# Deeper ring of split adjacency tiles in passes 4, 7 and 8, housed in the squares buffer, with squares now saved in passes 1 to 3 only

A Trainium2 kernel in raw Bass, reviewed for correctness before it was run.

## The reference

~~~python
import numpy as np
import jax
import jax.numpy as jnp
def _softmax(x, axis=-1):
    return jax.nn.softmax(x, axis=axis)
def _gelu(x):
    return jax.nn.gelu(x, approximate=True)
def _silu(x):
    return jax.nn.silu(x)
def _sigmoid(x):
    return jax.nn.sigmoid(x)
def _layernorm(x, axis=-1, eps=1e-05):
    m = jnp.mean(x, axis=axis, keepdims=True)
    v = jnp.var(x, axis=axis, keepdims=True)
    return (x - m) / jnp.sqrt(v + eps)
def _scatter_add(tgt, idx, src, axis=0):
    return tgt.at[idx].add(src)
def _segment_sum(src, seg, n):
    return jax.ops.segment_sum(src, seg, n)
kernel_name = 'mk_adj_resnorm_d4_adj_r2_1ef789'
def setup_inputs(seed: int=0):
    np.random.seed(seed)
    _w = jnp.asarray
    def _rec_inputs():
        import jax
        import jax.numpy as jnp
        _gk = jax.random.key(seed)
        x = -0.000929 + 1 * jax.random.normal(jax.random.fold_in(_gk, 1), (4096, 128), jnp.float32)
        _a = jax.random.bernoulli(jax.random.fold_in(_gk, 2), 0.00195312, (4096, 4096))
        _a = jnp.logical_or(_a, jnp.swapaxes(_a, -1, -2))
        _a = jnp.logical_or(_a, jnp.eye(4096, dtype=bool))
        _af = _a.astype(jnp.float32)
        _af = _af * jax.random.uniform(jax.random.fold_in(_gk, 3), (4096, 4096), jnp.float32, 0.05, 0.0598829)
        adj = _af
        return (x, adj)
    x, adj = _rec_inputs()
    def _L0_gnn_setup():
        import jax, jax.numpy as jnp
        import numpy as np
        N, F_DIM, H_DIM = (4096, 128, 128)
        def _gwnn_layer(features, wavelets, wavelets_inv, W, filt):
            xw = features @ W
            spec = wavelets_inv @ xw
            spec = filt[:, None] * spec
            return wavelets @ spec
        key = jax.random.key(seed)
        ks = jax.random.split(key, 7)
        inp = {'input': jax.random.normal(ks[0], (N, F_DIM), dtype=jnp.float32), 'wavelets': jax.random.normal(ks[1], (N, N), dtype=jnp.float32) / np.sqrt(N), 'wavelets_inv': jax.random.normal(ks[2], (N, N), dtype=jnp.float32) / np.sqrt(N), 'W1': jax.random.uniform(ks[3], (F_DIM, H_DIM), dtype=jnp.float32, minval=-np.sqrt(6.0 / (F_DIM + H_DIM)), maxval=np.sqrt(6.0 / (F_DIM + H_DIM))), 'f1': jax.random.uniform(ks[4], (N,), dtype=jnp.float32, minval=0.9, maxval=1.1), 'W2': jax.random.uniform(ks[5], (H_DIM, H_DIM), dtype=jnp.float32, minval=-np.sqrt(6.0 / (H_DIM + H_DIM)), maxval=np.sqrt(6.0 / (H_DIM + H_DIM))), 'f2': jax.random.uniform(ks[6], (N,), dtype=jnp.float32, minval=0.9, maxval=1.1)}
        return inp
    _L0_gnn_all = _L0_gnn_setup()
    _L0_gnn_in = {k: v for k, v in _L0_gnn_all.items() if k in ('W1', 'f1', 'W2', 'f2')}
    del _L0_gnn_all
    def _L1_gnn_setup():
        import jax, jax.numpy as jnp
        import numpy as np
        N = 8192
        F_IN = 128
        F_OUT = 128
        key = jax.random.key(seed)
        k1, k2, k3 = jax.random.split(key, 3)
        x = jax.random.normal(k1, (N, F_IN), dtype=jnp.float32)
        adj = jax.random.uniform(k2, (N, N), dtype=jnp.float32)
        stdv = 1.0 / np.sqrt(F_OUT)
        w = jax.random.uniform(k3, (2 * F_IN, F_OUT), dtype=jnp.float32, minval=-stdv, maxval=stdv)
        return {'input': x, 'adj': adj, 'weight': w}
    _L1_gnn_all = _L1_gnn_setup()
    _L1_gnn_in = {k: v for k, v in _L1_gnn_all.items() if k in ('weight',)}
    del _L1_gnn_all
    def _L2_gnn_setup():
        import jax, jax.numpy as jnp
        import numpy as np
        import math
        N = 4096
        D_IN = 128
        H = 128
        GATE_TEMPERATURE = 1.0
        LN_EPS = 1e-05
        key = jax.random.key(seed)
        ks = jax.random.split(key, 10)
        s_msg = 1.0 / math.sqrt(D_IN)
        s_gate = 1.0 / math.sqrt(H)
        s_upd = 1.0 / math.sqrt(D_IN + H)
        return {'node_features': jax.random.normal(ks[0], (N, D_IN), dtype=jnp.float32), 'adj_matrix': jax.random.uniform(ks[1], (N, N), dtype=jnp.float32), 'recency_prior': jax.random.uniform(ks[2], (N, N), dtype=jnp.float32), 'W_msg': jax.random.uniform(ks[3], (D_IN, H), jnp.float32, -s_msg, s_msg), 'b_msg': jax.random.uniform(ks[4], (H,), jnp.float32, -s_msg, s_msg), 'W_q': jax.random.uniform(ks[5], (H, H), jnp.float32, -s_gate, s_gate), 'W_k': jax.random.uniform(ks[6], (H, H), jnp.float32, -s_gate, s_gate), 'gate_bias': jnp.float32(-1.0), 'W_upd': jax.random.uniform(ks[7], (D_IN + H, H), jnp.float32, -s_upd, s_upd), 'b_upd': jax.random.uniform(ks[8], (H,), jnp.float32, -s_upd, s_upd), 'ln_gamma': jnp.ones((H,), jnp.float32), 'ln_beta': jnp.zeros((H,), jnp.float32)}
    _L2_gnn_all = _L2_gnn_setup()
    _L2_gnn_in = {k: v for k, v in _L2_gnn_all.items() if k in ('W_msg', 'b_msg', 'W_q', 'W_k', 'gate_bias', 'W_upd', 'b_upd', 'ln_gamma', 'ln_beta')}
    del _L2_gnn_all
    def _L3_gnn_setup():
        import jax, jax.numpy as jnp
        import numpy as np
        N = 8192
        U = 128
        AVG_DEGREE = 32
        key = jax.random.key(seed)
        kx, ka, kw = jax.random.split(key, 3)
        x = jax.random.normal(kx, (N, U), dtype=jnp.float32)
        adj = (jax.random.uniform(ka, (N, N)) < AVG_DEGREE / N).astype(jnp.float32)
        W = jax.random.normal(kw, (U, U), dtype=jnp.float32) * 0.05
        b = jnp.zeros((U,), dtype=jnp.float32)
        return {'x': x, 'adj': adj, 'W': W, 'b': b}
    _L3_gnn_all = _L3_gnn_setup()
    _L3_gnn_in = {k: v for k, v in _L3_gnn_all.items() if k in ('W', 'b')}
    del _L3_gnn_all
    return {'x': x, 'adj': adj, 'L0_gnn_W1': _L0_gnn_in['W1'], 'L0_gnn_f1': _L0_gnn_in['f1'], 'L0_gnn_W2': _L0_gnn_in['W2'], 'L0_gnn_f2': _L0_gnn_in['f2'], 'L1_gnn_weight': _L1_gnn_in['weight'], 'L2_gnn_W_msg': _L2_gnn_in['W_msg'], 'L2_gnn_b_msg': _L2_gnn_in['b_msg'], 'L2_gnn_W_q': _L2_gnn_in['W_q'], 'L2_gnn_W_k': _L2_gnn_in['W_k'], 'L2_gnn_gate_bias': _L2_gnn_in['gate_bias'], 'L2_gnn_W_upd': _L2_gnn_in['W_upd'], 'L2_gnn_b_upd': _L2_gnn_in['b_upd'], 'L2_gnn_ln_gamma': _L2_gnn_in['ln_gamma'], 'L2_gnn_ln_beta': _L2_gnn_in['ln_beta'], 'L3_gnn_W': _L3_gnn_in['W'], 'L3_gnn_b': _L3_gnn_in['b']}
def reference(x, adj, L0_gnn_W1, L0_gnn_f1, L0_gnn_W2, L0_gnn_f2, L1_gnn_weight, L2_gnn_W_msg, L2_gnn_b_msg, L2_gnn_W_q, L2_gnn_W_k, L2_gnn_gate_bias, L2_gnn_W_upd, L2_gnn_b_upd, L2_gnn_ln_gamma, L2_gnn_ln_beta, L3_gnn_W, L3_gnn_b):
    import jax
    import jax.numpy as jnp
    def _L0_gnn_ref(input, wavelets, wavelets_inv, W1, f1, W2, f2):
        import jax, jax.numpy as jnp
        import numpy as np
        N, F_DIM, H_DIM = (4096, 128, 128)
        def _gwnn_layer(features, wavelets, wavelets_inv, W, filt):
            xw = features @ W
            spec = wavelets_inv @ xw
            spec = filt[:, None] * spec
            return wavelets @ spec
        h1 = jax.nn.relu(_gwnn_layer(input, wavelets, wavelets_inv, W1, f1))
        out = _gwnn_layer(h1, wavelets, wavelets_inv, W2, f2)
        return out
    def _L1_gnn_ref(input, adj, weight):
        import jax, jax.numpy as jnp
        import numpy as np
        N = 8192
        F_IN = 128
        F_OUT = 128
        support = adj @ input
        h = jnp.concatenate([input, support], axis=1)
        return h @ weight
    def _L2_gnn_ref(node_features, adj_matrix, recency_prior, W_msg, b_msg, W_q, W_k, gate_bias, W_upd, b_upd, ln_gamma, ln_beta):
        import jax, jax.numpy as jnp
        import numpy as np
        import math
        N = 4096
        D_IN = 128
        H = 128
        GATE_TEMPERATURE = 1.0
        LN_EPS = 1e-05
        messages = node_features @ W_msg + b_msg
        q = messages @ W_q
        k = messages @ W_k
        scale = math.sqrt(H) * max(GATE_TEMPERATURE, 1e-06)
        logits = q @ k.T / scale + gate_bias
        probs = jax.nn.sigmoid(logits)
        gates_masked = probs * adj_matrix * recency_prior
        aggregated = gates_masked @ messages
        updated = jnp.concatenate([node_features, aggregated], axis=1) @ W_upd + b_upd
        updated = jax.nn.relu(updated)
        mu = jnp.mean(updated, axis=-1, keepdims=True)
        var = jnp.var(updated, axis=-1, keepdims=True)
        out = (updated - mu) * jax.lax.rsqrt(var + LN_EPS) * ln_gamma + ln_beta
        return out
    def _L3_gnn_ref(x, adj, W, b):
        import jax, jax.numpy as jnp
        import numpy as np
        N = 8192
        U = 128
        AVG_DEGREE = 32
        adj = jax.lax.stop_gradient(adj)
        neigh1 = adj @ x
        x1 = jax.nn.swish(neigh1 @ W + b)
        neigh2 = adj @ x1
        x2 = jax.nn.swish(neigh2 @ W + b)
        return x2
    x = _layernorm(x + _L0_gnn_ref(x, adj, adj, L0_gnn_W1, L0_gnn_f1, L0_gnn_W2, L0_gnn_f2), axis=-1)
    x = _layernorm(x + _L1_gnn_ref(x, adj, L1_gnn_weight), axis=-1)
    x = _layernorm(x + _L2_gnn_ref(x, adj, adj, L2_gnn_W_msg, L2_gnn_b_msg, L2_gnn_W_q, L2_gnn_W_k, L2_gnn_gate_bias, L2_gnn_W_upd, L2_gnn_b_upd, L2_gnn_ln_gamma, L2_gnn_ln_beta), axis=-1)
    x = _layernorm(x + _L3_gnn_ref(x, adj, L3_gnn_W, L3_gnn_b), axis=-1)
    return x
_drawn_inputs = setup_inputs
def setup_inputs(seed=0):
    import zlib
    import numpy as np
    out = dict(_drawn_inputs(seed))
    spreads = {'L2_gnn_ln_gamma': (1.0, 0.2), 'L2_gnn_ln_beta': (0.0, 0.1), 'L3_gnn_b': (0.0, 0.1)}
    factors = {'L0_gnn_W1': 4.282,
     'L0_gnn_f1': 200.0,
     'L0_gnn_f2': 200.0,
     'L2_gnn_W_msg': 8.0,
     'L2_gnn_b_msg': 200.0,
     'L2_gnn_W_q': 38.594,
     'L2_gnn_W_k': 8.0,
     'L3_gnn_W': 3.314}
    for name, (base, spread) in spreads.items():
        noise = np.random.default_rng([zlib.crc32(name.encode()), seed]).standard_normal(out[name].shape)
        drawn = base * np.exp(spread * noise) if base else spread * noise
        out[name] = jnp.asarray(drawn.astype(out[name].dtype))
    for name, factor in factors.items():
        out[name] = (out[name] * factor).astype(out[name].dtype)
    return out
~~~

## The kernel before

This version passed the check below.

Parts that the change does not touch are left out, as marked.

~~~python
from collections import namedtuple
from contextlib import ExitStack
import concourse.bass as bass
from concourse import mybir
P = 128
N = 4096
F = 128
NB = N // P
CH = 1024
NC = N // CH
CB = CH // P
SJ = 2
STEPS = NB // SJ
LOADS = 5
RING = 4
BANK = 512
HALVES = CH // BANK
HB = CB // HALVES
PASSES = 8
GATED = 6
AHEAD = 4
LONE_LOGITS = 5
A_EXP = 10
G_EXP = 12
Y_EXP = [3, -2, 0, -5, 5, 2, 5, 5]
Q_EXP, K_EXP = -3, 4
LN_EPS = 1e-5
RSQRT_GUESS = 0x5F3759DF
G_RING = 4
NEWTON = 3
ALU = mybir.AluOpType
ACT = mybir.ActivationFunctionType
AX = mybir.AxisListType.X
F32 = mybir.dt.float32
F16 = mybir.dt.float16
UP, DOWN = [0, 1, 2, 3], [3, 2, 1, 0]
ORDER = {0: UP, 1: UP, 2: DOWN, 3: UP, 4: DOWN, 5: UP, 6: UP, 7: UP, 8: DOWN}
WHOLE = (1, 7)
HALF = (2, 3, 4, 5, 8)
AHEAD_OF = (1, 2, 3, 4, 7)
LATE = (4,)
SAVED_IN = {(2, 0): 1, (3, 0): 1, (3, 1): 1, (2, 3): 2, (1, 3): 2, (0, 3): 2, (0, 2): 2, (1, 0): 3, (2, 1): 3,
            (3, 2): 3, (1, 2): 4, (0, 1): 4, (3, 3): 3, (2, 2): 3, (1, 1): 4, (0, 0): 4}
SQUARE_SLOTS = 4
GATED_ORDER = {0: [1, 2, 0, 3], 1: [0, 2, 3, 1], 2: [0, 1, 3, 2], 3: [0, 1, 2, 3]}
PER_CHUNK = {
    "rows": {0: 1, 1: 1, 2: 1, 3: 1, 4: 2, 5: 5, 6: 1, 7: 2, 8: 2},
    "x_T": {4: 1, 5: 1},
    "relu_z": {2: 1},
    "val": {1: 1, 3: 1, 4: 1, 5: 1, 6: 1},
    "nonlin": {6: 1, 7: 1, 8: 1},
    "swished": {7: 1, 8: 1},
    "resid": {6: 1, 8: 1},
    "ln": {4: 1, 5: 1, 6: 2, 8: 1},
    "msg": {5: 1},
    "qk": {5: 2},
}
def nth(stage, p, k, run=0):
    per = PER_CHUNK[stage]
    return NC * sum(n for q, n in per.items() if q < p) + per[p] * k + run + 1
OWN, BOTH, TAIL = "own", "own and next, step by step", "own, then next"
GROUP = STEPS // NC
Block = namedtuple("Block", "p k i j mode")
def blocks_of(p):
    o = ORDER[p]
    both, last = (BOTH, TAIL) if p in AHEAD_OF else (OWN, OWN)
    if p == GATED:
        at = [(k, j, OWN) for k in range(NC) for j in GATED_ORDER[k]]
    elif p in WHOLE:
        at = [(0, 0, OWN), (0, 1, OWN), (0, 2, OWN), (1, 1, OWN), (0, 3, OWN), (1, 2, OWN), (1, 3, OWN), (1, 0, both),
              (2, 2, OWN), (2, 3, OWN), (2, 0, both), (2, 1, both), (3, 3, OWN), (3, 0, both), (3, 1, both),
              (3, 2, last)]
    else:
        at = [(1, 1, OWN), (0, 0, OWN), (1, 0, OWN if p in LATE else last), (2, 2, OWN), (2, 0, both), (2, 1, both),
              (3, 3, OWN), (3, 0, both), (3, 1, both), (3, 2, last)]
        if p - 1 in LATE:
            at.insert(3, (2, 3, OWN))
    return [Block(p, k, o[k], o[j], mode) for k, j, mode in at]
Step = namedtuple("Step", "n p k i j0")
Unit = namedtuple("Unit", "step use s first last")
def plan():
    steps, units = [], []
    for p in range(1, PASSES + 1):
        for b in blocks_of(p):
            group = [Step(len(steps) + t, p, b.k, b.i, (b.j * GROUP + t) * SJ) for t in range(GROUP)]
            steps += group
            if p == GATED:
                units += [(st, "own", s) for st in group for s in range(SJ)]
            elif b.mode == BOTH:
                units += [(st, use, None) for st in group for use in ("own", "next")]
            else:
                units += [(st, "own", None) for st in group]
                if b.mode == TAIL:
                    units += [(st, "next", None) for st in group]
    key = [(st.p, st.k, use) for st, use, _ in units]
    first, last = {}, {}
    for n, x in enumerate(key):
        first.setdefault(x, n)
        last[x] = n
    return steps, [Unit(st, use, s, first[x] == n, last[x] == n) for n, ((st, use, s), x) in enumerate(zip(units, key))]
STREAM, UNITS = plan()
FIRST_USE, LAST_USE, SUM_DONE = {}, {}, {}
for _n, _u in enumerate(UNITS):
    FIRST_USE.setdefault(_u.step.n, _n)
    LAST_USE[_u.step.n] = _n
    SUM_DONE[_u.step.p, _u.step.k, _u.use] = _n
PLAIN_BEFORE = [sum(st.p != GATED for st in STREAM[:n]) for n in range(len(STREAM) + 1)]
GATED_FROM = PLAIN_BEFORE.index(PLAIN_BEFORE[-1] - sum(st.p > GATED for st in STREAM))
SQUARED = [st.n for st in STREAM if SAVED_IN.get((st.i, st.j0 * P // CH)) == st.p]
SQUARED_BEFORE = [sum(n < m for n in SQUARED) for m in range(len(STREAM) + 1)]
SAVED = sorted((p, k) for p, k, use in SUM_DONE if use == "next")
LAST_GATED = 10 + GATED
LENGTH = {0: 1, 1: 4, 2: 3, 3: 3, 4: 7, 5: 10, 6: 23, 7: 4, 8: 9, LAST_GATED: 14}
def timing(p, k):
    return LAST_GATED if (p, k) == (GATED, NC - 1) else p
def epilogues():
    out = [(0, k, k) for k in range(NC)]
    for p in range(1, PASSES + 1):
        for k in range(NC):
            q, kk, before = out[-1]
            out.append((p, k, max(SUM_DONE[p, k, "own"] + 1, before + LENGTH[timing(q, kk)])))
    return out[:-1]
EPILOGUES = epilogues()
def epilogue_by_unit():
    at = {}
    for p, k in SAVED:
        at.setdefault(SUM_DONE[p, k, "next"] + 1, []).append((p, k, "save"))
    for p, k, start in EPILOGUES:
        for t in range(LENGTH[timing(p, k)] + 1):
            at.setdefault(start + t, []).append((p, k, t))
    return at
DUE_AT = epilogue_by_unit()
THE_END = max(DUE_AT)
def build(nc, adj, x, xt, W1, f1, W2, f2, Wcat, W_msg, b_msg, W_qT, W_kT, gate_bias, W_upd, b_upd, ln_g,
          ln_b, W3, b3, out):
    with ExitStack() as ctx:
        def sb(name, shape, dt=F32):
            return ctx.enter_context(nc.sbuf_tensor(name, shape, dt))
        def sem(name):
            return ctx.enter_context(nc.semaphore(name))
        a_ring = sb("a_ring", [P, LOADS, SJ, CH])
        a_hi = sb("a_hi", [P, RING, SJ, CH], F16)
        a_lo = sb("a_lo", [P, RING, SJ, CH], F16)
        y_hi = sb("y_hi", [P, 2, N], F16)
        y_lo = sb("y_lo", [P, 2, N], F16)
        x_rows = sb("x_rows", [P, NB, F])
        x_T = sb("x_T", [P, N])
        squares = sb("squares", [P, SQUARE_SLOTS, SJ * CH])
        qT_hi, qT_lo, kT_hi, kT_lo = [squares[:, t, :].bitcast(F16) for t in range(SQUARE_SLOTS)]
        gates = sb("gates", [P, G_RING, CH])
        z_T = sb("z_T", [P, CH])
        val = sb("val", [P, CB, F])
        tmp = sb("tmp", [P, CB, F])
        tmp_T = tmp[:, :, :].rearrange("p b f -> p (b f)")
        xn = sb("xn", [P, CB, F])
        xn_T = xn[:, :, :].rearrange("p b f -> p (b f)")
        bn = sb("bn", [P, CB, 6])
        moments = sb("moments", [P, CB, 2])
        stats = sb("stats", [P, 3, CB])
        ident = sb("ident", [P, P])
        w1, w2, w3 = sb("w1", [P, F]), sb("w2", [P, F]), sb("w3", [P, F])
        wcat, wupd = sb("wcat", [P, 2, F]), sb("wupd", [P, 2, F])
        wmsg, w_qk = sb("wmsg", [P, F]), sb("w_qk", [P, F])
        wqT, wkT = tmp[:, 0, :], tmp[:, 1, :]
        f1c, f2c = sb("f1c", [P, NB]), sb("f2c", [P, NB])
        bmsg, gbias, b3c = sb("bmsg", [P, 1]), sb("gbias", [P, 1]), sb("b3c", [P, 1])
        bupd, gam, bet = sb("bupd", [P, F]), sb("gam", [P, F]), sb("bet", [P, F])
        acc = ctx.enter_context(nc.psum_tensor("acc", [P, 2, CH], F32))
        spare = ctx.enter_context(nc.psum_tensor("spare", [P, CH], F32))
        rows = ctx.enter_context(nc.psum_tensor("rows", [P, CB, F], F32))
# ... lines 171 to 174 left out
        s_id0, s_id = sem("ident_zero"), sem("ident_ready")
        s_ahi, s_alo, s_unit = sem("a_hi_ready"), sem("a_lo_ready"), sem("unit_multiplied")
        s_lg, s_pr = sem("logits_ready"), sem("probs_ready")
        s_save = sem("squares_to_save")
        s_stored = [sem(f"squares_stored{i}") for i in range(SQUARE_SLOTS)]
        s_g, s_glo = sem("gates_ready"), sem("g_lo_ready")
        s_ghi = sem("g_hi_ready")
        s_rows, s_xT = sem("rows_written"), sem("x_T_saved")
        s_zt, s_val, s_nl, s_sw = sem("z_T_ready"), sem("val_ready"), sem("nonlinearity_done"), sem("swish_done")
# ... lines 184 to 192 left out
        saved_squares = nc.dram_tensor("saved_squares", (NC, STEPS, P, SJ, CH), F32, kind="Internal").ap()
# ... lines 194 to 199 left out
        SMALL = 16 * len(small)
# ... lines 201 to 206 left out
        def normalised(p, k, run=0):
            return xn[:, :, :] if p == GATED and run == 0 else x_chunk(p, k)
        def x_chunk(p, k):
            i = ORDER[p][k]
            return x_rows[:, i * CB:(i + 1) * CB, :]
        def x_T_chunk(p, k):
            i = ORDER[p][k]
            return x_T[:, i * CH:(i + 1) * CH]
        def y_chunk(y, p, k):
            i = ORDER[p][k]
            return y[:, p % 2, i * CH:(i + 1) * CH]
        def flat(v):
            return v.rearrange("p b f -> p (b f)")
        def y_ready(p, j):
            return NC * p + ORDER[p].index(j) + 1
        def epilogue(stages, since, until):
            for n in range(since, until + 1):
                for p, k, t in DUE_AT.get(n, []):
                    for stage in stages.get(timing(p, k), {}).get(t, []):
                        stage(p, k)
            return max(since, until + 1)
        def freed(st):
            return LAST_USE[st.n - RING] + 1 if st.n >= RING else 0
        def loaded(st):
            return a_ring[:, st.n % LOADS, :, :]
        def slot(t, st):
            return t[:, st.n % RING, :, :]
        def half(v, h):
            return v[:, h * HB:(h + 1) * HB, :]
        def half_T(v, h):
            return v[:, h * BANK:(h + 1) * BANK]
        def last(stage, n):
            return nth(stage, PASSES, NC - 1) - 1 + n
        def part(i):
            return gates[:, i, :]
        def gated_index(st, s):
            return (st.n - GATED_FROM) * SJ + s
        def square_slot(st):
            return SQUARED_BEFORE[st.n] % SQUARE_SLOTS
        def slot_free(u):
            before = STREAM[GATED_FROM + u // SJ - RING]
            return LAST_USE[before.n] + 1 - (SJ - 1 - u % SJ if before.p == GATED else 0)
        def in_idle_sums(u):
            return u % NB >= LONE_LOGITS and (u - LONE_LOGITS) % 2 == 0
        def logits_of(u):
            return acc[:, (u // NB + 1) % 2, :] if in_idle_sums(u) else spare[:, :]
        def logits_before(u):
            v = u - 1
            while v >= 0 and in_idle_sums(v) != in_idle_sums(u):
                v -= 1
            return v if in_idle_sums(u) is False or v // NB == u // NB else -1
        def takes_over(p, k):
            return (p - 1, NC - 1 - k) in SAVED
        def back(p):
            return 2.0 ** -((G_EXP if p == GATED else A_EXP) + Y_EXP[p - 1])
        def buffers_free(eng, p, k):
            if p == PASSES and k:
                eng.wait_ge(s_ln, nth("ln", p, k - 1))
            else:
                eng.wait_ge(s_y, NC * p + k)
            if p in (4, 5) and (p, k) != (4, 0):
                q, kk = (p, k - 1) if k else (p - 1, NC - 1)
                eng.wait_ge(s_xT, nth("x_T", q, kk))
# ... lines 270 to 275 left out
        def _(sp):
            def load(st):
                if st.n >= LOADS:
                    before = STREAM[st.n - LOADS]
                    if before.p == GATED:
                        sp.wait_ge(s_g, gated_index(before, SJ - 1) + 1)
                    else:
                        sp.wait_ge(s_alo, PLAIN_BEFORE[before.n] + 1)
                        if before.n in SQUARED:
                            sp.wait_ge(s_save, SQUARED_BEFORE[before.n] + 1)
                source = adj
                if st.p == GATED:
                    source = saved_squares
                    if st.n == GATED_FROM:
                        for t in range(SQUARE_SLOTS):
                            sp.wait_ge(s_stored[t], 16 * len(SQUARED) // SQUARE_SLOTS)
                sp.dma_start(loaded(st), source[st.i, st.j0 // SJ]).then_inc(s_a[st.n % LOADS], 16)
                if st.n >= LOADS and before.n in SQUARED:
                    sp.dma_start(saved_squares[before.i, before.j0 // SJ],
                                 squares[:, square_slot(before), :].rearrange("p (s c) -> p s c", s=SJ)
                                 ).then_inc(s_stored[square_slot(before)], 16)
            for ic in range(NC):
                sp.dma_start(x_T[:, ic * CH:(ic + 1) * CH], xt[:, ic * CH:(ic + 1) * CH]).then_inc(s_xt[ic], 16)
# ... lines 299 to 308 left out
        def _(pe):
# ... lines 310 to 363 left out
            def message_rows(p, k):
                pe.wait_ge(s_qk, nth("qk", p, k, 1))
                transposes(lambda b: blk(tmp_T, b))
            stages = {
                0: {0: [project]},
                1: {2: [project, query_key_weights]},
                2: {2: [project]},
                3: {1: [project]},
                4: {1: [project], 7: [x_transposes]},
                5: {1: [project], 5: [x_transposes], 6: [messages], 7: [queries], 9: [message_rows]},
                6: {3: [project]},
                7: {1: [project], 3: [swished_rows]},
                8: {2: [project], 3: [swished_rows]},
                LAST_GATED: {1: [project]},
            }
            at = 0
            def product(unit, s, halves=range(HALVES)):
                st = unit.step
                y_pass = st.p - 1 if unit.use == "own" else st.p
                sums = acc[:, st.k % 2, :] if unit.use == "own" else spare[:, :]
                j = st.j0 + s
                begins = unit.first and s == (unit.s or 0)
                ends = unit.last and s == SJ - 1
                for t, (y, a) in enumerate([(y_hi, a_hi), (y_hi, a_lo), (y_lo, a_hi)]):
                    for h in halves:
                        mm = pe.matmul(sums[:, h * BANK:(h + 1) * BANK], blk(y[:, y_pass % 2, :], j),
                                       slot(a, st)[:, s, h * BANK:(h + 1) * BANK],
                                       start=(begins and t == 0), stop=(ends and t == 2))
                return mm
            def logit(u):
                st = STREAM[GATED_FROM + u // SJ]
                j = st.j0 + u % SJ
                before = logits_before(u)
                if before >= 0:
                    pe.wait_ge(s_pr, before + 1)
                if u % NB == LONE_LOGITS:
                    pe.wait_ge(s_zt, NC * (GATED - 1) + st.k)
                if j % CB == 0 and st.k == 0:
                    pe.wait_ge(s_qk, nth("qk", 5, ORDER[5].index(j // CB), 1 if u == 0 else 0))
                if u % NB == 0 and st.k:
                    pe.wait_ge(s_qk, nth("qk", 5, ORDER[5].index(st.i), 1))
                for t, (k, q) in enumerate([(kT_hi, qT_hi), (kT_hi, qT_lo), (kT_lo, qT_hi)]):
                    for h in range(HALVES):
                        mm = pe.matmul(logits_of(u)[:, h * BANK:(h + 1) * BANK], blk(k, j),
                                       q[:, st.i * CH + h * BANK:st.i * CH + (h + 1) * BANK],
                                       start=(t == 0), stop=(t == 2))
                mm.then_inc(s_lg, 1)
            pe.wait_ge(s_w1, 16)
            for n, unit in enumerate(UNITS[:-GROUP]):
                at = epilogue(stages, at, n)
                if 0 <= n - FIRST_USE[GATED_FROM] + AHEAD < NB * NC:
                    logit(n - FIRST_USE[GATED_FROM] + AHEAD)
# ... lines 416 to 419 left out
                elif FIRST_USE[st.n] == n:
                    pe.wait_ge(s_alo, PLAIN_BEFORE[st.n] + 1)
                if unit.first and unit.use == "own" and (st.p, st.k) not in ((1, 0), (1, 1)):
                    pe.wait_ge(s_zt, NC * (st.p - 1) + st.k - 1)
                if unit.first and unit.use == "next" and not SAVED.index((st.p, st.k)):
                    pe.wait_ge(s_wqk, 1)
                if unit.first and unit.use == "next" and SAVED.index((st.p, st.k)):
                    pe.wait_ge(s_saved, SAVED.index((st.p, st.k)))
                if st.j0 % CB == 0 and not unit.s:
                    pe.wait_ge(s_y, y_ready(st.p - 1 if unit.use == "own" else st.p, st.j0 // CB))
                for s in range(SJ) if unit.s is None else [unit.s]:
                    mm = product(unit, s)
                mm.then_inc(s_unit, 1)
            epilogue(stages, at, THE_END)
            def half_step(t, h):
                unit = UNITS[t - GROUP]
# ... lines 436 to 440 left out
            def project_half(h):
                pe.wait_ge(s_zt, NC * PASSES - 1 + h + 1)
                pe.matmul(half_T(flat(rows[:, :, :]), h), w3[:], half_T(z_T, h), start=True,
                          stop=True).then_inc(s_rows, 1)
# ... lines 445 to 459 left out
        def _(act):
            act.dma_start(w1[:], W1).then_inc(s_w1, 16)
            def evacuate(p, k):
                if not takes_over(p, k):
                    act.wait_ge(s_unit, SUM_DONE[p, k, "own"] + 1)
                    buffers_free(act, p, k)
                    act.activation(z_T[:, :], acc[:, k % 2, :], ACT.Copy, scale=back(p)).then_inc(s_zt, 1)
            def save_sums(p, k):
                i = ORDER[p][k]
                act.wait_ge(s_unit, SUM_DONE[p, k, "next"] + 1)
                act.wait_ge(s_zt, NC * (p - 1) + k + 1)
                act.activation(part(i), spare[:, :], ACT.Copy, scale=back(p + 1)).then_inc(s_saved, 1)
            def relu_z(p, k):
                act.wait_ge(s_zt, NC * (p - 1) + k + 1)
                act.activation(z_T[:, :], z_T[:, :], ACT.Relu).then_inc(s_zrelu, 1)
            def y_high(p, k):
# ... lines 476 to 479 left out
                else:
                    act.wait_ge(s_ln, nth("ln", p, k, PER_CHUNK["ln"][p] - 1))
                act.activation(y_chunk(y_hi, p, k), y_source(p, k), ACT.Copy, scale=2.0 ** Y_EXP[p]).then_inc(s_yhi, 1)
            def save_x_T(p, k):
                act.wait_ge(s_rows, nth("rows", p, k, 1))
                act.activation(x_T_chunk(p, k), flat(rows[:, :, :]), ACT.Copy).then_inc(s_xT, 1)
            def save_m_T(p, k):
                act.wait_ge(s_rows, nth("rows", p, k, 2))
                act.activation(tmp_T, flat(rows[:, :, :]), ACT.Identity, bias=bmsg[:, 0:1]).then_inc(s_msg, 1)
            def save_w_qk(p, k):
                if k == 0:
                    act.wait_ge(s_wqk_product, 1)
                    act.activation(w_qk[:], spare[:, :F], ACT.Copy).then_inc(s_wqk, 1)
            def qk_high(run, dst, exp):
                def go(p, k):
                    i = ORDER[p][k]
                    if k == 0 and not run:
                        for t in range(SQUARE_SLOTS):
                            act.wait_ge(s_stored[t], 16 * len(SQUARED) // SQUARE_SLOTS)
                    if run:
                        act.wait_ge(s_rows, nth("rows", p, k, 3))
                    else:
                        act.wait_ge(s_msg, nth("msg", p, k))
                    act.activation(dst[:, i * CH:(i + 1) * CH], flat(rows[:, :, :]) if run else tmp_T, ACT.Copy,
                                   scale=2.0 ** exp).then_inc(s_qkhi, 1)
                return go
            def relu(p, k):
                act.wait_ge(s_val, nth("val", p, k))
                act.activation(val[:, :, :], val[:, :, :], ACT.Relu).then_inc(s_nl, 1)
            def sigmoid(p, k):
                act.wait_ge(s_rows, nth("rows", p, k))
                act.activation(tmp_T, flat(rows[:, :, :]), ACT.Sigmoid, bias=b3c[:, 0:1]).then_inc(s_nl, 1)
            stages = {
                0: {0: [y_high]},
                1: {0: [evacuate], 1: [save_w_qk], 2: [y_high]},
                2: {0: [evacuate, relu_z], 2: [y_high]},
                3: {0: [evacuate], 2: [y_high]},
                4: {0: [evacuate], 5: [y_high], 7: [save_x_T]},
                5: {0: [evacuate], 5: [save_x_T], 6: [save_m_T], 7: [qk_high(0, kT_hi, K_EXP)],
                    8: [qk_high(1, qT_hi, Q_EXP)], 9: [y_high]},
                6: {1: [evacuate], 6: [relu], 23: [y_high]},
                7: {0: [evacuate], 2: [sigmoid], 3: [y_high]},
                8: {0: [evacuate], 2: [sigmoid]},
                LAST_GATED: {0: [evacuate], 3: [relu], 14: [y_high]},
            }
            for p in AHEAD_OF:
                stages[p]["save"] = [save_sums]
            at = 0
            def split_high(st):
                act.wait_ge(s_a[st.n % LOADS], 16 * (st.n // LOADS + 1))
                if st.n >= RING:
                    act.wait_ge(s_unit, freed(st))
                act.activation(slot(a_hi, st), loaded(st), ACT.Copy, scale=2.0 ** A_EXP).then_inc(s_ahi, 1)
                if st.n in SQUARED:
                    n = SQUARED_BEFORE[st.n]
                    if n >= SQUARE_SLOTS:
                        act.wait_ge(s_stored[square_slot(st)], 16 * (n // SQUARE_SLOTS))
                    act.activation(squares[:, square_slot(st), :].rearrange("p (s c) -> p s c", s=SJ), loaded(st),
                                   ACT.Square).then_inc(s_save, 1)
            def gate_high(u):
                st = STREAM[GATED_FROM + u // SJ]
                act.wait_ge(s_g, u + 1)
                act.wait_ge(s_unit, slot_free(u))
                act.activation(slot(a_hi, st)[:, u % SJ, :], gates[:, u % G_RING, :], ACT.Copy).then_inc(s_ghi, 1)
            for st in STREAM:
                if st.p != GATED:
                    at = epilogue(stages, at, freed(st))
                    split_high(st)
                    continue
                for s in range(SJ):
                    u = gated_index(st, s)
                    at = epilogue(stages, at, FIRST_USE[st.n] + s - AHEAD + 1)
                    act.wait_ge(s_lg, u + 1)
                    if u >= G_RING:
                        act.wait_ge(s_glo, u - G_RING + 1)
                    elif u == 0:
                        act.wait_ge(s_zt, NC * (GATED - 1) - 1)
                    act.activation(gates[:, u % G_RING, :], logits_of(u), ACT.Sigmoid, bias=gbias[:, 0:1],
                                   scale=2.0 ** -(Q_EXP + K_EXP) * F ** -0.5).then_inc(s_pr, 1)
                    if u >= 1:
                        gate_high(u - 1)
                    if u == NB * NC - 1:
                        gate_high(u)
            epilogue(stages, at, THE_END)
            for h in range(HALVES):
                act.wait_ge(s_half, h + 1)
                if h == 0:
                    buffers_free(act, PASSES, NC - 1)
                act.activation(half_T(z_T, h), half_T(acc[:, (NC - 1) % 2, :], h), ACT.Copy,
                               scale=back(PASSES)).then_inc(s_zt, 1)
                act.wait_ge(s_rows, last("rows", 1 if h == 0 else 3))
                act.activation(half_T(tmp_T, h), half_T(flat(rows[:, :, :]), h), ACT.Sigmoid,
                               bias=b3c[:, 0:1]).then_inc(s_nl, 1)
        @block.vector
        def _(dve):
            def take_over(p, k):
                if takes_over(p, k):
# ... lines 577 to 580 left out
                    dve.scalar_tensor_tensor(out=z_T[:, :], in0=acc[:, k % 2, :], scalar=back(p), in1=part(i),
                                             op0=ALU.mult, op1=ALU.add).then_inc(s_zt, 1)
            def y_low(p, k):
                dve.wait_ge(s_yhi, NC * p + k + 1)
                dve.scalar_tensor_tensor(out=y_chunk(y_lo, p, k), in0=y_source(p, k), scalar=2.0 ** Y_EXP[p],
                                         in1=y_chunk(y_hi, p, k), op0=ALU.mult, op1=ALU.subtract).then_inc(s_y, 1)
            def values(p, k):
                i = ORDER[p][k]
                dve.wait_ge(s_rows, nth("rows", p, k))
                if p == 1 and k == 0:
                    dve.wait_ge(s_small, SMALL)
                if p == 4 and k == 0:
# ... lines 593 to 600 left out
            def swish(p, k):
                dve.wait_ge(s_nl, nth("nonlin", p, k))
                dve.scalar_tensor_tensor(out=xn_T, in0=flat(rows[:, :, :]), scalar=b3c[:, 0:1], in1=tmp_T, op0=ALU.add,
                                         op1=ALU.mult).then_inc(s_sw, 1)
            def residual(p, k):
                if p == GATED:
# ... lines 607 to 610 left out
                dve.tensor_tensor(val[:, :, :], update[:, :, :], x_chunk(p, k), ALU.add).then_inc(s_res, 1)
            def moments_of(blocks, before):
                for b in blocks:
                    dve.bn_stats(bn[:, b, :], val[:, b, :]).then_inc(s_bn, 1)
                dve.wait_ge(s_bn, before + len(blocks))
                for b in blocks:
                    dve.bn_aggr(moments[:, b, :], bn[:, b, :]).then_inc(s_moments, 1)
            def rstd_of(blocks, moments_done, n):
# ... lines 619 to 627 left out
                for step in range(NEWTON):
                    done = 3 * (NEWTON * (n - 1) + step)
                    if step:
                        dve.wait_ge(s_newton, done)
                    dve.tensor_tensor(t, r, r, ALU.mult).then_inc(s_newton, 1)
                    dve.wait_ge(s_newton, done + 1)
                    dve.scalar_tensor_tensor(out=t, in0=t, scalar=-0.5, in1=var, op0=ALU.mult,
                                             op1=ALU.mult).then_inc(s_newton, 1)
                    dve.wait_ge(s_newton, done + 2)
                    dve.scalar_tensor_tensor(out=r, in0=t, scalar=1.5, in1=r, op0=ALU.add,
                                             op1=ALU.mult).then_inc(s_newton, 1)
            def ln_moments(run, ready, stage):
                def go(p, k):
# ... lines 641 to 648 left out
            def normalise_blocks(blocks, dst, n):
                dve.wait_ge(s_newton, 3 * NEWTON * n)
                for b in blocks:
                    op = dve.tensor_scalar(dst(b), val[:, b, :], moments[:, b, 0:1], stats[:, 1, b:b + 1], ALU.subtract,
                                           ALU.mult)
                op.then_inc(s_ln, 1)
            def normalise(run):
# ... lines 656 to 658 left out
            def normalise_affine(p, k):
                n = nth("ln", p, k, 0)
                dve.wait_ge(s_newton, 3 * NEWTON * n)
                for b in range(CB):
                    dve.scalar_tensor_tensor(out=xn[:, b, :], in0=val[:, b, :], scalar=moments[:, b, 0:1], in1=gam[:, :],
                                             op0=ALU.subtract, op1=ALU.mult).then_inc(s_scaled, 1)
                for b in range(CB):
                    dve.wait_ge(s_scaled, CB * (nth("resid", p, k) - 1) + b + 1)
                    op = dve.scalar_tensor_tensor(out=xn[:, b, :], in0=xn[:, b, :], scalar=stats[:, 1, b:b + 1],
                                                  in1=bet[:, :], op0=ALU.mult, op1=ALU.add)
                op.then_inc(s_ln, 1)
            def qk_low(run, hi, lo, exp):
                def go(p, k):
                    i = ORDER[p][k]
                    dve.wait_ge(s_qkhi, nth("qk", p, k, run))
                    dve.scalar_tensor_tensor(out=lo[:, i * CH:(i + 1) * CH],
                                             in0=flat(rows[:, :, :]) if run else tmp_T, scalar=2.0 ** exp,
                                             in1=hi[:, i * CH:(i + 1) * CH], op0=ALU.mult,
                                             op1=ALU.subtract).then_inc(s_qk, 1)
                return go
            stages = {
                0: {0: [y_low]},
                1: {0: [take_over], 1: [values], 2: [y_low]},
                2: {0: [take_over], 2: [y_low]},
                3: {0: [take_over], 1: [values], 2: [y_low]},
                4: {0: [take_over], 1: [values, ln_moments(0, s_val, "val"), ln_rstd(0), normalise(0)], 5: [y_low]},
                5: {0: [take_over], 1: [values], 2: [ln_moments(0, s_val, "val"), ln_rstd(0), normalise(0)],
                    7: [qk_low(0, kT_hi, kT_lo, K_EXP)], 8: [qk_low(1, qT_hi, qT_lo, Q_EXP)], 9: [y_low]},
                6: {5: [values], 8: [ln_moments(0, s_nl, "nonlin")], 10: [ln_rstd(0)], 12: [normalise_affine],
                    15: [residual], 17: [ln_moments(1, s_res, "resid")], 20: [ln_rstd(1)], 21: [normalise(1)],
                    23: [y_low]},
                7: {2: [swish], 3: [y_low]},
                8: {0: [take_over], 2: [swish], 4: [residual], 5: [ln_moments(0, s_res, "resid")], 6: [ln_rstd(0), normalise(0)]},
                LAST_GATED: {2: [values], 4: [ln_moments(0, s_nl, "nonlin")], 5: [ln_rstd(0)], 6: [normalise_affine],
                    8: [residual], 10: [ln_moments(1, s_res, "resid")], 11: [ln_rstd(1), normalise(1)], 14: [y_low]},
            }
            at = 0
            def split_low(st):
                dve.wait_ge(s_ahi, PLAIN_BEFORE[st.n] + 1)
                dve.scalar_tensor_tensor(out=slot(a_lo, st).rearrange("p s c -> p (s c)"),
                                         in0=loaded(st).rearrange("p s c -> p (s c)"), scalar=2.0 ** A_EXP,
                                         in1=slot(a_hi, st).rearrange("p s c -> p (s c)"), op0=ALU.mult,
                                         op1=ALU.subtract).then_inc(s_alo, 1)
            def gate_low(u):
                st = STREAM[GATED_FROM + u // SJ]
                dve.wait_ge(s_ghi, u + 1)
                dve.tensor_tensor(slot(a_lo, st)[:, u % SJ, :], gates[:, u % G_RING, :], slot(a_hi, st)[:, u % SJ, :],
                                  ALU.subtract).then_inc(s_glo, 1)
            for st in STREAM:
                if st.p != GATED:
                    at = epilogue(stages, at, freed(st))
                    split_low(st)
                    continue
                for s in range(SJ):
                    u = gated_index(st, s)
                    at = epilogue(stages, at, FIRST_USE[st.n] + s - AHEAD + 1)
                    dve.wait_ge(s_pr, u + 1)
                    dve.wait_ge(s_a[st.n % LOADS], 16 * (st.n // LOADS + 1))
                    dve.scalar_tensor_tensor(out=gates[:, u % G_RING, :], in0=gates[:, u % G_RING, :],
                                             scalar=2.0 ** G_EXP, in1=loaded(st)[:, s, :], op0=ALU.mult,
                                             op1=ALU.mult).then_inc(s_g, 1)
                    if u >= 1:
                        gate_low(u - 1)
                    if u == NB * NC - 1:
                        gate_low(u)
            epilogue(stages, at, THE_END)
            def swish_half(h):
                dve.wait_ge(s_nl, last("nonlin", h + 1))
                dve.scalar_tensor_tensor(out=half_T(xn_T, h), in0=half_T(flat(rows[:, :, :]), h), scalar=b3c[:, 0:1],
                                         in1=half_T(tmp_T, h), op0=ALU.add, op1=ALU.mult).then_inc(s_sw, 1)
            def moments_half(h):
                dve.wait_ge(s_rows, last("rows", 2 if h == 0 else 4))
                dve.tensor_tensor(half(val, h), half(rows, h), half(x_chunk(PASSES, NC - 1), h),
                                  ALU.add).then_inc(s_res, 1)
                dve.wait_ge(s_res, last("resid", h + 1))
# ... lines 734 to 736 left out
            def normalise_half(h):
                first = ORDER[PASSES][NC - 1] * CB
                normalise_blocks(range(h * HB, (h + 1) * HB), lambda b: x_rows[:, first + b, :], last("ln", h + 1))
            swish_half(0)
# ... lines 741 to 748 left out
        def _(pool):
# ... lines 750 to 758 left out
            at = 0
            pool.wait_ge(s_alo, RING)
            for dst, src in small:
                pool.dma_start(dst, src).then_inc(s_small, 16)
# ... lines 763 to 765 left out
def kernel(**inputs):
# ... lines 767 to 790 left out
    for name, a in laid_out.items():
        arrays[f"{name}_dram"] = a
        args[name] = nc.dram_tensor(f"{name}_dram", a.shape, mybir.dt.from_np(a.dtype), kind="ExternalInput").ap()
    args["out"] = nc.dram_tensor("out_dram", (P, NB, F), F32, kind="ExternalOutput").ap()
# ... lines 795 to 798 left out
~~~

## The change

The change lets ACT and DVE split adjacency tiles further ahead of the tensor engine in passes 4, 7 and 8. It gives those passes eight fp16 high/low slots: the four of `a_hi`/`a_lo` and four more cut from `squares`, which is idle in those passes. `SAVED_IN` is redrawn so that every squared block is stored by the end of pass 3. `freed` now follows the previous user of the same slot, and a new `placed` with `LEAD = 6` decides where epilogue work falls among the splits.

~~~diff
--- before.py
+++ after.py
@@ -38,11 +38,14 @@
 WHOLE = (1, 7)
 HALF = (2, 3, 4, 5, 8)
 AHEAD_OF = (1, 2, 3, 4, 7)
 LATE = (4,)
-SAVED_IN = {(2, 0): 1, (3, 0): 1, (3, 1): 1, (2, 3): 2, (1, 3): 2, (0, 3): 2, (0, 2): 2, (1, 0): 3, (2, 1): 3,
-            (3, 2): 3, (1, 2): 4, (0, 1): 4, (3, 3): 3, (2, 2): 3, (1, 1): 4, (0, 0): 4}
+SAVED_IN = {(1, 0): 1, (2, 0): 1, (2, 1): 1, (3, 0): 1, (3, 1): 1, (3, 2): 1, (2, 3): 2, (1, 3): 2, (1, 2): 2,
+            (0, 3): 2, (0, 2): 2, (0, 1): 2, (0, 0): 3, (1, 1): 3, (2, 2): 3, (3, 3): 3}
 SQUARE_SLOTS = 4
+DEEP = (4, 7, 8)
+DEEP_RING = RING + SQUARE_SLOTS
+LEAD = 6
 GATED_ORDER = {0: [1, 2, 0, 3], 1: [0, 2, 3, 1], 2: [0, 1, 3, 2], 3: [0, 1, 2, 3]}
 PER_CHUNK = {
     "rows": {0: 1, 1: 1, 2: 1, 3: 1, 4: 2, 5: 5, 6: 1, 7: 2, 8: 2},
     "x_T": {4: 1, 5: 1},
@@ -107,8 +110,15 @@
 PLAIN_BEFORE = [sum(st.p != GATED for st in STREAM[:n]) for n in range(len(STREAM) + 1)]
 GATED_FROM = PLAIN_BEFORE.index(PLAIN_BEFORE[-1] - sum(st.p > GATED for st in STREAM))
 SQUARED = [st.n for st in STREAM if SAVED_IN.get((st.i, st.j0 * P // CH)) == st.p]
 SQUARED_BEFORE = [sum(n < m for n in SQUARED) for m in range(len(STREAM) + 1)]
+PASS_FIRST = {p: next(st.n for st in STREAM if st.p == p) for p in range(1, PASSES + 1)}
+def slot_number(st):
+    return (st.n - PASS_FIRST[min(st.p, 7)]) % DEEP_RING if st.p in DEEP else st.n % RING
+BEFORE_IN_SLOT, _user = {}, {}
+for _st in STREAM:
+    BEFORE_IN_SLOT[_st.n] = _user.get(slot_number(_st))
+    _user[slot_number(_st)] = _st.n
 SAVED = sorted((p, k) for p, k, use in SUM_DONE if use == "next")
 LAST_GATED = 10 + GATED
 LENGTH = {0: 1, 1: 4, 2: 3, 3: 3, 4: 7, 5: 10, 6: 23, 7: 4, 8: 9, LAST_GATED: 14}
 def timing(p, k):
@@ -145,8 +155,9 @@
         y_lo = sb("y_lo", [P, 2, N], F16)
         x_rows = sb("x_rows", [P, NB, F])
         x_T = sb("x_T", [P, N])
         squares = sb("squares", [P, SQUARE_SLOTS, SJ * CH])
+        deep = [squares[:, t, :].bitcast(F16).rearrange("p (v s c) -> p v s c", v=2, s=SJ) for t in range(SQUARE_SLOTS)]
         qT_hi, qT_lo, kT_hi, kT_lo = [squares[:, t, :].bitcast(F16) for t in range(SQUARE_SLOTS)]
         gates = sb("gates", [P, G_RING, CH])
         z_T = sb("z_T", [P, CH])
         val = sb("val", [P, CB, F])
@@ -225,13 +236,21 @@
                     for stage in stages.get(timing(p, k), {}).get(t, []):
                         stage(p, k)
             return max(since, until + 1)
         def freed(st):
-            return LAST_USE[st.n - RING] + 1 if st.n >= RING else 0
+            before = BEFORE_IN_SLOT[st.n]
+            return 0 if before is None else LAST_USE[before] + 1
+        def placed(st):
+            lead = LEAD if st.p in DEEP else RING
+            return LAST_USE[st.n - lead] + 1 if st.n >= lead else 0
         def loaded(st):
             return a_ring[:, st.n % LOADS, :, :]
-        def slot(t, st):
-            return t[:, st.n % RING, :, :]
+        def high(st):
+            t = slot_number(st)
+            return a_hi[:, t, :, :] if t < RING else deep[t - RING][:, 0, :, :]
+        def low(st):
+            t = slot_number(st)
+            return a_lo[:, t, :, :] if t < RING else deep[t - RING][:, 1, :, :]
         def half(v, h):
             return v[:, h * HB:(h + 1) * HB, :]
         def half_T(v, h):
             return v[:, h * BANK:(h + 1) * BANK]
@@ -383,12 +402,12 @@
                 sums = acc[:, st.k % 2, :] if unit.use == "own" else spare[:, :]
                 j = st.j0 + s
                 begins = unit.first and s == (unit.s or 0)
                 ends = unit.last and s == SJ - 1
-                for t, (y, a) in enumerate([(y_hi, a_hi), (y_hi, a_lo), (y_lo, a_hi)]):
+                for t, (y, a) in enumerate([(y_hi, high(st)), (y_hi, low(st)), (y_lo, high(st))]):
                     for h in halves:
                         mm = pe.matmul(sums[:, h * BANK:(h + 1) * BANK], blk(y[:, y_pass % 2, :], j),
-                                       slot(a, st)[:, s, h * BANK:(h + 1) * BANK],
+                                       a[:, s, h * BANK:(h + 1) * BANK],
                                        start=(begins and t == 0), stop=(ends and t == 2))
                 return mm
             def logit(u):
                 st = STREAM[GATED_FROM + u // SJ]
@@ -526,11 +545,14 @@
                 stages[p]["save"] = [save_sums]
             at = 0
             def split_high(st):
                 act.wait_ge(s_a[st.n % LOADS], 16 * (st.n // LOADS + 1))
-                if st.n >= RING:
+                if freed(st):
                     act.wait_ge(s_unit, freed(st))
-                act.activation(slot(a_hi, st), loaded(st), ACT.Copy, scale=2.0 ** A_EXP).then_inc(s_ahi, 1)
+                if st.p == min(DEEP) and st.n - RING == PASS_FIRST[st.p]:
+                    for t in range(SQUARE_SLOTS):
+                        act.wait_ge(s_stored[t], 16 * len(SQUARED) // SQUARE_SLOTS)
+                act.activation(high(st), loaded(st), ACT.Copy, scale=2.0 ** A_EXP).then_inc(s_ahi, 1)
                 if st.n in SQUARED:
                     n = SQUARED_BEFORE[st.n]
                     if n >= SQUARE_SLOTS:
                         act.wait_ge(s_stored[square_slot(st)], 16 * (n // SQUARE_SLOTS))
@@ -539,12 +561,12 @@
             def gate_high(u):
                 st = STREAM[GATED_FROM + u // SJ]
                 act.wait_ge(s_g, u + 1)
                 act.wait_ge(s_unit, slot_free(u))
-                act.activation(slot(a_hi, st)[:, u % SJ, :], gates[:, u % G_RING, :], ACT.Copy).then_inc(s_ghi, 1)
+                act.activation(high(st)[:, u % SJ, :], gates[:, u % G_RING, :], ACT.Copy).then_inc(s_ghi, 1)
             for st in STREAM:
                 if st.p != GATED:
-                    at = epilogue(stages, at, freed(st))
+                    at = epilogue(stages, at, placed(st))
                     split_high(st)
                     continue
                 for s in range(SJ):
                     u = gated_index(st, s)
@@ -694,20 +716,20 @@
             }
             at = 0
             def split_low(st):
                 dve.wait_ge(s_ahi, PLAIN_BEFORE[st.n] + 1)
-                dve.scalar_tensor_tensor(out=slot(a_lo, st).rearrange("p s c -> p (s c)"),
+                dve.scalar_tensor_tensor(out=low(st).rearrange("p s c -> p (s c)"),
                                          in0=loaded(st).rearrange("p s c -> p (s c)"), scalar=2.0 ** A_EXP,
-                                         in1=slot(a_hi, st).rearrange("p s c -> p (s c)"), op0=ALU.mult,
+                                         in1=high(st).rearrange("p s c -> p (s c)"), op0=ALU.mult,
                                          op1=ALU.subtract).then_inc(s_alo, 1)
             def gate_low(u):
                 st = STREAM[GATED_FROM + u // SJ]
                 dve.wait_ge(s_ghi, u + 1)
-                dve.tensor_tensor(slot(a_lo, st)[:, u % SJ, :], gates[:, u % G_RING, :], slot(a_hi, st)[:, u % SJ, :],
+                dve.tensor_tensor(low(st)[:, u % SJ, :], gates[:, u % G_RING, :], high(st)[:, u % SJ, :],
                                   ALU.subtract).then_inc(s_glo, 1)
             for st in STREAM:
                 if st.p != GATED:
-                    at = epilogue(stages, at, freed(st))
+                    at = epilogue(stages, at, placed(st))
                     split_low(st)
                     continue
                 for s in range(SJ):
                     u = gated_index(st, s)
~~~

## The check

The check is the build for the chip, then a run in the instruction-level simulator with its race detector on. The run must end, and the outputs must be finite and agree with the reference within bounds. The ways it can end:

A. it passes
B. a data race: two accesses to the same memory (SBUF, PSUM or DRAM) that nothing orders, a PSUM bank conflict among them
C. a semaphore race: a wait that different increments can meet, or an increment or clear that is not ordered with a wait and can change what the wait sees
D. deadlock or hang: instructions wait on each other for ever, whether the build finds the cycle, the simulator stops, or the run times out
E. NaN or inf turns up in an output or on the way
F. wrong values: finite, but they differ from the reference by more than the check allows
G. a read of memory that was never written or still holds another tile's data, or an access out of bounds
H. the build refuses the kernel: no space, an operand or instruction that the hardware rules do not allow, or a check of the builder such as low-precision accumulation
I. the chip stops the program with an error

## The review, before the run

**Saved squares.** Pass 1 streams all 16 blocks, pass 2 (DOWN) streams i ≤ j, and pass 3 (UP) streams i ≥ j. The new table takes 6, 6 and 4 blocks, and each is present in its pass. That gives 64 steps, 16 per slot, so `16 * len(SQUARED) // SQUARE_SLOTS` is 256, an exact count. Slot reuse is guarded by `act.wait_ge(s_stored[square_slot(st)], ...)`. The store for step m is issued in `load(m+5)`, which needs only step m, so these waits form no cycle.

**Squares memory in pass 4.** The first deep slot is used by the fifth step of the pass, and ACT waits there for all four `s_stored` totals. The last store goes out with the load of that same step, so this does not block. DVE follows through `s_ahi`.

**Squares memory in passes 5 to 7.** `qk_high` runs after `s_rows`/`s_msg` of pass 5. PE issues the `s_rows` increments after every pass 4 matmul, and ACT raises `s_msg` only after a wait on `s_rows`. Before pass 7, ACT has waited `s_lg` for all 128 logits, so overwriting `qT`/`kT` is ordered.

**Shapes and space.** A squares slot is 2048 fp32, or 4096 fp16, which is 2×2×1024. No new SBUF is allocated. The values written are the same as before, so numerics do not change.

**Slot numbers.** The passes start at steps 0, 64, 104, 144, 184, 228, 292 and 356, all multiples of 4. Slots 0 to 3 therefore line up at each change of ring. Step 184 follows 176 in slot 0, and `slot_free` remains right for pass 6.

**Order of splits and epilogues on ACT.** This deserves the least trust. The old code ran every stage due up to `freed(st)` and then waited for `freed(st)`. The new code runs stages up to `placed(st)` but still waits for `freed(st)`. Inside a deep pass `freed` looks 8 steps back and `placed` 6, so the wait is the earlier point. On entry to pass 4, steps 144 to 147 sit in slots 0 to 3, whose last users are 140 to 143. There `freed` looks 4 back and `placed` 6 back, so the wait is the later point.

Let U be the first unit of pass 4. Pass 3 ends with block (3,2) in TAIL mode. The own units of steps 140..143 are U-8..U-5, and their next units are U-4..U-1. Block (3,1) before it is BOTH, so `LAST_USE[139]` is U-9 and `LAST_USE[138]` is U-11.

`SUM_DONE[3,3,"own"]` is U-5, so the (3,3) epilogue starts at U-4. ACT's `evacuate` is due at U-4 and PE's `project` at U-3. `takes_over(3,3)` asks for (2,0) in `SAVED`, which is absent, so ACT really is the one that writes `z_T`.

- Step 143: ACT runs stages up to `LAST_USE[139]+1` = U-8.
- Step 144: `placed` is U-10, so nothing runs. ACT waits `s_unit` ≥ U-3. Unit U-4 does not need (3,3), so this passes.
- Step 145: `placed` is U-8, so again nothing runs. ACT waits `s_unit` ≥ `LAST_USE[141]+1` = U-2, meaning unit U-3 is done.
- PE, before unit U-3, executes `project(3,3)`. It reads `z_T`, so it must wait for the `s_zt` increment of `evacuate(3,3)`.
- That `evacuate` comes later in ACT's stream, behind the wait of step 145.

PE waits for ACT and ACT waits for PE. DVE cannot help: it stops at `s_ahi` for step 145 at the latest. The body of `project` is not shown, but `project_half` waits on `s_zt`, and an unordered read of `z_T` would have failed before the change.

**Entry to pass 7.** The same inversion exists, but the gated loop has already carried `at` to U7-3. The (6,2) epilogue ended at U7-9 and (6,3) starts at U7, so only ACT's `evacuate(6,3)` falls in the gap, at the wait of step 295 for `s_unit` ≥ U7; PE's `project(6,3)` is due at U7+1, behind unit U7-1, so that wait does not need it. Only the entry to pass 4 closes the cycle. Running stages up to the larger of `placed` and `freed` would remove it.

Chances: A 4%, B 2%, C 1%, D 90%, E 0.5%, F 1%, G 0.5%, H 1%, I 0%.

Forecast: D.

## The result

The version deadlocked.

~~~text
DeadlockException: Deadlock detected!
simulate(): machine quiescent with 53 timeline(s) still parked — deadlock:
  core 0 I-11705: parked on SemWait { wait: SyncWait { sync_type: semaphore, id: 114, ant_name: Some("a_hi_ready"), wait_mode: sem_ge_imm, wait_value: Some(146), wait_reg: None }, receive_overhead_ns: 7 }
  core 0 I-11707: parked on DeviceAcquire { device: Engine { engine: DVE, component: WAIT_STAGE }, role: OTHER, parts: DeviceParts { mask: 65535, mode: 0 } }
  core 0 I-11709: parked on DeviceAcquire { device: Engine { engine: DVE, component: WAIT_STAGE }, role: OTHER, parts: DeviceParts { mask: 65535, mode: 0 } }
  core 0 I-11711: parked on DeviceAcquire { device: Engine { engine: DVE, component: WAIT_STAGE }, role: OTHER, parts: DeviceParts { mask: 65535, mode: 0 } }
  core 0 I-11713: parked on DeviceAcquire { device: Engine { engine: DVE, component: WAIT_STAGE }, role: OTHER, parts: DeviceParts { mask: 65535, mode: 0 } }
  core 0 I-11715: parked on DeviceAcquire { device: Engine { engine: DVE, component: WAIT_STAGE }, role: OTHER, parts: DeviceParts { mask: 65535, mode: 0 } }
  core 0 I-11717: parked on DeviceAcquire { device: Engine { engine: DVE, component: WAIT_STAGE }, role: OTHER, parts: DeviceParts { mask: 65535, mode: 0 } }
  core 0 I-11719: parked on DeviceAcquire { device: Engine { engine: DVE, component: WAIT_STAGE }, role: OTHER, parts: DeviceParts { mask: 65535, mode: 0 } }
  core 0 I-11721: parked on DeviceAcquire { device: Engine { engine: DVE, component: WAIT_STAGE }, role: OTHER, parts: DeviceParts { mask: 65535, mode: 0 } }
  core 0 I-11729: parked on DeviceAcquire { device: Engine { engine: DVE, component: ISSUE_QUEUE }, role: OTHER, parts: DeviceParts { mask: 65535, mode: 0 } }
  core 0 I-13962: parked on SemWait { wait: SyncWait { sync_type: semaphore, id: 138, ant_name: Some("ln_done"), wait_mode: sem_ge_imm, wait_value: Some(17), wait_reg: None }, receive_overhead_ns: 8 }
  core 0 I-3900: parked on DeviceAcquire { device: Engine { engine: PE, component: WAIT_STAGE }, role: OTHER, parts: DeviceParts { mask: 65535, mode: 0 } }
  core 0 I-3900: parked on SemWait { wait: SyncWait { sync_type: semaphore, id: 129, ant_name: Some("z_T_ready"), wait_mode: sem_ge_imm, wait_value: Some(12), wait_reg: None }, receive_overhead_ns: 29 }
  core 0 I-3901: parked on DeviceAcquire { device: Engine { engine: PE, component: WAIT_STAGE }, role: OTHER, parts: DeviceParts { mask: 65535, mode: 0 } }
  core 0 I-3902: parked on DeviceAcquire { device: Engine { engine: P
~~~

## The repair

A later version passed the same check. Against the failing version:

~~~diff
--- before.py
+++ after.py
@@ -235,19 +235,19 @@
                 for p, k, t in DUE_AT.get(n, []):
                     for stage in stages.get(timing(p, k), {}).get(t, []):
                         stage(p, k)
             return max(since, until + 1)
         def freed(st):
             before = BEFORE_IN_SLOT[st.n]
             return 0 if before is None else LAST_USE[before] + 1
         def placed(st):
             lead = LEAD if st.p in DEEP else RING
-            return LAST_USE[st.n - lead] + 1 if st.n >= lead else 0
+            return max(LAST_USE[st.n - lead] + 1, freed(st)) if st.n >= lead else 0
         def loaded(st):
             return a_ring[:, st.n % LOADS, :, :]
         def high(st):
             t = slot_number(st)
             return a_hi[:, t, :, :] if t < RING else deep[t - RING][:, 0, :, :]
         def low(st):
             t = slot_number(st)
             return a_lo[:, t, :, :] if t < RING else deep[t - RING][:, 1, :, :]
         def half(v, h):
~~~

## Why

**The lines.** Each split of a plain step on ACT does two things in order: `at = epilogue(stages, at, placed(st))`, then `act.wait_ge(s_unit, freed(st))` inside `split_high`. Before the change both points were `freed(st)`, so every stage due up to that unit was issued ahead of the wait. Afterwards the stages run only to `LAST_USE[st.n - lead] + 1`, with `LEAD = 6` in the passes of `DEEP`. On entry to pass 4 the slots 0 to 3 were last used only four steps back, so there `freed` is the later point.

**The count.** Pass 1 has 10 OWN blocks of 4 units and 6 BOTH or TAIL blocks of 8, which is 88 units. Passes 2 and 3 have 64 each, so pass 4 begins at unit 216 and at step 144. Pass 3 ends in a TAIL block: steps 140 to 143 have own units 208 to 211 and next units 212 to 215. `SUM_DONE[3,3,"own"]` is 211, so epilogue (3,3) starts at 212: ACT's `evacuate` is due at 212 and PE's `project` at 213. `takes_over(3,3)` is false, because (2,0) is not in `SAVED`, so ACT must write `z_T`.

| ACT step | stages run to | `s_unit` wait |
|---|---|---|
| 143 | 208 | on an earlier unit, passes |
| 144 | 206, nothing new | 213 |
| 145 | 208, nothing new | 214 |
| 146 | 213, would include `evacuate` | not reached |

**The cycle, in code order.** In ACT's stream the wait for 214 at step 145 stands before `evacuate(3,3)`, which is issued at step 146. In PE's stream `project(3,3)` stands before unit 213, whose completion takes `s_unit` to 214. ACT waits for unit 213. PE waits for the `s_zt` increment of `evacuate(3,3)`.

**The tool's text.** `z_T_ready` with `wait_value: Some(12)` is NC*(3-1)+3+1, the increment of `evacuate(3,3)`. The first unit of (4,1), unit 216, also waits for 12. If PE stood there, however, `s_unit` would be 216 and ACT would be past step 145. `a_hi_ready` with `Some(146)` is DVE in `split_low` of step 145, held by ACT. `ln_done` with `Some(17)` is the first chunk of pass 8, a waiter far downstream.

**The repair.** The only changed line is `return max(LAST_USE[st.n - lead] + 1, freed(st)) if st.n >= lead else 0`. Now `placed` is never earlier than the unit the split waits for. At step 144 it becomes 213, so `evacuate(3,3)` is issued before the first of these waits. Its own waits, `s_unit` at 212 and, in `buffers_free`, `s_y` at 15, do not depend on unit 213. PE can then project and go on. This cures the order of work; no wait was removed or weakened.

The new `SAVED_IN`, the `deep` views, the waits on `s_stored`, and `high`/`low` are the same in the failing and the passing version, so none of them needed correcting. The deep wait on `s_stored` comes at step 148, after the stall.

**Not settled.** The printed message breaks off before any line for ACT, so its wait for 214 comes from the code. The body of `project` is left out; its wait is read from the value 12 and from `project_half`. Whether a `LEAD` of 4, or the larger lead only after the entry to a deep pass, would also do was not run.

## On a chip

It would hang on a chip too: the cycle is made of semaphore waits in the in-order streams of ACT and PE. Apart from PE for `s_unit` and ACT for `s_zt`, DVE's `take_over` also raises `s_zt`, but not for (3,3), and DVE is itself held at step 145. This rests on the code, and on the Trainium skill's "Debugging Trainium Hangs", which lists an unsatisfiable set of semaphore waits as a cause of kernel hangs.

## The review in hindsight

The review named the cause, the place and the letter. The deciding step was to ask, at the entries to passes 4 and 7, which of `placed` and `freed` is the later: "On entry to pass 4, steps 144 to 147 sit in slots 0 to 3, whose last users are 140 to 143." It then placed `evacuate(3,3)` and `project(3,3)` against the wait of step 145. The tool's 146 is the `s_ahi` count of step 145 and its 12 is the `s_zt` value of `evacuate(3,3)`, as this predicts, and the repair is the one it proposed.

One side claim is wrong but harmless: "The last store goes out with the load of that same step." In the new `SAVED_IN` pass 3 saves only the diagonal blocks. The last of these is block (3,3), steps 128 to 131, so its final store is queued with the load of step 136, well before the deep wait of step 148. The last block of pass 3 is saved in pass 1. The conclusion that this wait does not block still holds.

## What to carry to other kernels

When one number decides both what an engine issues before a wait and what the wait is for, splitting it in two needs a check for places where the issue point falls behind the wait point. Make that check at each change from one ring depth to another, because a lead that is safe in steady state can be too long while the first slots still belong to the shallower ring. Write out both numbers for the first few steps and list the work due between them. If another engine needs that work before the awaited event, the two engines deadlock.
